# A change to a kernel

A Trainium2 kernel in raw Bass. Each change is traced through the code before it is run; then its result is given, and at the end why.

## The inputs

The reference program's inputs, by name, type and shape:

~~~text
dense_ctx: float32 [512, 16]
ids: int32 [512, 48]
tbl_0: float32 [1000, 32]
tbl_1: float32 [12500, 32]
tbl_2: float32 [1000, 32]
tbl_3: float32 [125000, 32]
tbl_4: float32 [1000, 32]
tbl_5: float32 [125000, 32]
tbl_6: float32 [1000, 32]
tbl_7: float32 [12500, 32]
tbl_8: float32 [12500, 32]
tbl_9: float32 [1000, 32]
tbl_10: float32 [1000, 32]
tbl_11: float32 [1000, 32]
tbl_12: float32 [125000, 32]
tbl_13: float32 [125000, 32]
tbl_14: float32 [1000, 32]
tbl_15: float32 [1250, 32]
tbl_16: float32 [125000, 32]
tbl_17: float32 [12500, 32]
tbl_18: float32 [1250, 32]
tbl_19: float32 [125000, 32]
tbl_20: float32 [1000, 32]
tbl_21: float32 [1000, 32]
tbl_22: float32 [1250, 32]
tbl_23: float32 [125000, 32]
tbl_24: float32 [12500, 32]
tbl_25: float32 [1000, 32]
tbl_26: float32 [12500, 32]
tbl_27: float32 [12500, 32]
tbl_28: float32 [1000, 32]
tbl_29: float32 [1000, 32]
tbl_30: float32 [1000, 32]
tbl_31: float32 [1000, 32]
tbl_32: float32 [1250, 32]
tbl_33: float32 [1000, 32]
tbl_34: float32 [1000, 32]
tbl_35: float32 [1000, 32]
tbl_36: float32 [1250, 32]
tbl_37: float32 [1000, 32]
tbl_38: float32 [1250, 32]
tbl_39: float32 [1000, 32]
tbl_40: float32 [1250, 32]
tbl_41: float32 [1250, 32]
tbl_42: float32 [1000, 32]
tbl_43: float32 [1000, 32]
tbl_44: float32 [1000, 32]
tbl_45: float32 [1000, 32]
tbl_46: float32 [1000, 32]
tbl_47: float32 [1000, 32]
W_top1: float32 [448, 512]
b_top1: float32 [512]
W_top2: float32 [512, 256]
b_top2: float32 [256]
W_top3: float32 [256, 1]
L0_rec_W1: float32 [2304, 128]
L0_rec_b1: float32 [128]
L0_rec_W2: float32 [6144, 128]
L0_rec_b2: float32 [128]
L0_rec_W3: float32 [6144, 128]
L0_rec_b3: float32 [128]
~~~

## The kernel

This version passes the check below. Parts that the changes do not touch are left out, as marked.

~~~python
from contextlib import ExitStack
import numpy as np
import concourse.bass as bass
import concourse.mybir as mybir
ROWS = [1000, 12500, 1000, 125000, 1000, 125000, 1000, 12500, 12500, 1000, 1000, 1000, 125000, 125000,
        1000, 1250, 125000, 12500, 1250, 125000, 1000, 1000, 1250, 125000, 12500, 1000, 12500, 12500,
        1000, 1000, 1000, 1000, 1250, 1000, 1000, 1000, 1250, 1000, 1250, 1000, 1250, 1250, 1000, 1000,
        1000, 1000, 1000, 1000]
F = len(ROWS)
E = 32
B = 512
P = 128
NB = B // P
TILES = NB * E
CTX = 16
SHIFTS = F // 2 + 1
PAIRS = F * (F + 1) // 2
KT = -(-PAIRS // P)
Z = KT * P
XW = F + SHIFTS - 1
Q = 4
BANKS = F // Q
RING = 6
HID1, HID2 = 512, 256
TAKES = "ADADAADADADA"
A_BANKS = [n for n in range(BANKS) if TAKES[n] == "A"]
D_BANKS = [n for n in range(BANKS) if TAKES[n] == "D"]
NA, ND = len(A_BANKS), len(D_BANKS)
PRODS, FMAS = Q * NA, Q * ND
SUMS = 7
FREED = {1: 1, 2: 1, 3: 2, 4: 2, 5: 4, 6: 6}
PAIR_BANK = (1, 0, 0)
EPI1, EPI2, EPI3 = 6, 9, 5
HALF_RANGE = 2.0 ** -13
TINY = 1e-30
EXPONENT = 0x7F800000
def build(nc, ids, tables, ctx_in, w_pair, w_pair_t, w2, w3, b_cin, wt1, bt1, wt2, bt2, wt3, out):
    f32, f16, i32, u32 = mybir.dt.float32, mybir.dt.float16, mybir.dt.int32, mybir.dt.uint32
    ALU, ACT, AX = mybir.AluOpType, mybir.ActivationFunctionType, mybir.AxisListType
    with ExitStack() as stack:
        def sb(name, shape, dt=f32):
            return stack.enter_context(nc.sbuf_tensor(name, shape, dt))
        def ps(name, shape, dt=f32):
            return stack.enter_context(nc.psum_tensor(name, shape, dt))
        def sem(name):
            return stack.enter_context(nc.semaphore(name))
        def wait(eng, s, value):
            if not (isinstance(value, int) and value <= 0):
                eng.wait_ge(s, value)
        ids_sb = sb("ids_sb", [P, NB, F], i32)
        emb = sb("emb", [P, NB, F, E])
        xx = sb("xx", [P, TILES, XW])
        work = sb("work", [P, NA * Q * P + 2 * Z])
        prods = work[:, 0:NA * Q * P].rearrange("p (a k o) -> p a (k o)", a=NA, k=Q)
        z = work[:, NA * Q * P:NA * Q * P + Z]
        zT = work[:, NA * Q * P + Z:NA * Q * P + 2 * Z].rearrange("p (t c) -> p t c", c=P)
        w1s = sb("w1s", [P, KT, P])
        w1b = sb("w1b", [P, KT, P])
        whi = [sb(f"whi{l}", [P, F * P], f16) for l in (2, 3)]
        wlo = [sb(f"wlo{l}", [P, F * P], f16) for l in (2, 3)]
        bcin = sb("bcin", [P, 3, P])
        brow = sb("brow", [1, 3 * P])
        ones = sb("ones", [1, P])
        eye32 = sb("eye32", [P, P])
        eye16 = sb("eye16", [P, P], f16)
# ... lines 66 to 68 left out
        xc = sb("xc", [P, 2, 2, F])
# ... lines 70 to 77 left out
        pre = [sb(f"pre{l}", [P, P]) for l in (1, 2, 3)]
# ... lines 79 to 88 left out
        bt1_sb = sb("bt1_sb", [P, HID1 // P])
        bt2_sb = sb("bt2_sb", [P, HID2 // P])
        y_sb = sb("y_sb", [1, B])
        h1 = xx[:, 0:29, :].rearrange("p t w -> p (t w)")[:, 0:4 * B].rearrange("p (c n) -> p c n", n=B)
        h2 = xx[:, 29:58, :].rearrange("p t w -> p (t w)")[:, 0:2 * B].rearrange("p (c n) -> p c n", n=B)
        raw = [xx[:, :, :].rearrange("p t w -> p (t w)")[:, 0:F * P], work[:, 0:F * P]]
        ybank = [ps(f"y{n}", [P, Q * P]) for n in range(RING)]
        misc = [ps(f"m{n}", [P, Q * P]) for n in range(2)]
        s_ids, s_in, s_top = sem("ids_loaded"), sem("small_loaded"), sem("top_loaded")
# ... lines 98 to 100 left out
        s_wchain, s_wpe, s_split = sem("weight_scale_steps"), sem("weight_scale_pe"), sem("weights_hi")
        s_setup = sem("setup_done")
        s_xx = sem("xx_tiles")
        s_z, s_zt, s_zts = sem("z_ready"), sem("zT_in_psum"), sem("zT_saved")
        s_l1 = sem("layer1_in_psum")
        s_epi = [sem(f"epilogue{l}_steps") for l in (1, 2, 3)]
        s_hi = [sem(f"hi{l}_ready") for l in (1, 2)]
        s_xt, s_xts = [sem(f"xT{l}_in_psum") for l in (1, 2)], [sem(f"xT{l}_saved") for l in (1, 2)]
# ... lines 109 to 114 left out
        s_tt, s_tts, s_low, s_h1p, s_h1, s_h2p, s_h2, s_yp, s_ys, s_out = (
            sem(n) for n in ("hT_in_psum", "hT_saved", "low_ready", "h1_in_psum", "h1_ready", "h2_in_psum",
                             "h2_ready", "y_in_psum", "y_ready", "y_stored"))
        def bank_done(eng, layer, tile, n):
            if TAKES[n] == "A":
                wait(eng, s_prod[layer], tile * PRODS + Q * (A_BANKS.index(n) + 1))
            else:
                wait(eng, s_fma[layer], tile * FMAS + Q * (D_BANKS.index(n) + 1))
        def steps(eng, step):
            for v in (-3, -2, -1, 0):
                step(v, v % 2)
            with eng.Fori(0, (TILES - 4) // 2) as pair:
                step(pair * 2 + 1, 1)
                step(pair * 2 + 2, 0)
            for v in (TILES - 3, TILES - 2, TILES - 1):
                step(v, v % 2)
        def active(tile):
            return not isinstance(tile, int) or 0 <= tile < TILES
        block = stack.enter_context(nc.Block())
        @block.sync
        def _(sp):
            sp.dma_start(ids_sb[:], ids.rearrange("(b p) f -> p b f", p=P)).then_inc(s_ids, 16)
            for l, w in enumerate((w2, w3)):
                for c in range(4):
                    n = F * P // 4
                    sp.dma_start(raw[l][:, c * n:(c + 1) * n], w[:, c * n:(c + 1) * n]).then_inc(s_w[l][c], 16)
            sp.dma_start(w1s[:], w_pair).then_inc(s_in, 16)
            sp.dma_start(w1b[:], w_pair_t).then_inc(s_in, 16)
            for l in range(3):
                sp.dma_start(brow[:, l * P:(l + 1) * P], b_cin[l].rearrange("(a n) -> a n", a=1)).then_inc(s_in, 16)
            sp.dma_start(low[:, :, F:F + CTX], ctx_in.rearrange("(b p) c -> p b c", p=P)).then_inc(s_top, 16)
            sp.dma_start(wt1_sb[0:F, 0, :], wt1[0:F, :]).then_inc(s_top, 16)
            sp.dma_start(wt1_sb[F:F + CTX, 0, :], wt1[F + 3 * P:F + 3 * P + CTX, :]).then_inc(s_top, 16)
            sp.dma_start(wt1_sb[:, 1:4, :], wt1[F:F + 3 * P, :].rearrange("(c p) n -> p c n", p=P)).then_inc(s_top, 16)
            sp.dma_start(wt2_sb[:], wt2.rearrange("(c p) n -> p c n", p=P)).then_inc(s_top, 16)
            with nc.allow_non_contiguous_dma(reason="a few hundred bias and weight scalars"):
                sp.dma_start(wt3_sb[:], wt3.rearrange("(c p) n -> p (c n)", p=P)).then_inc(s_top, 16)
                sp.dma_start(bt1_sb[:], bt1.rearrange("(c p) -> p c", p=P)).then_inc(s_top, 16)
                sp.dma_start(bt2_sb[:], bt2.rearrange("(c p) -> p c", p=P)).then_inc(s_top, 16)
            sp.wait_ge(s_ys, 1)
            sp.dma_start(out.rearrange("n a -> a n"), y_sb[:]).then_inc(s_out, 16)
            sp.wait_ge(s_out, 16)
        @block.gpsimd
        def _(pool):
            def gather(b, fields):
                for f in fields:
                    pool.indirect_dma_start(
                        emb[:, b, f, :], None, tables[f],
                        bass.IndirectOffsetOnAxis(ap=ids_sb[:, b, f:f + 1], axis=0)).then_inc(s_gather[b], 16)
            def spread(b, e0, n):
                t0 = b * E + e0
                src = emb[:, b, :, e0:e0 + n].rearrange("p f e -> p e f")
                pool.wait_ge(s_gather[b], 16 * F)
                pool.tensor_copy(xx[:, t0:t0 + n, 0:F], src).then_inc(s_xx, n // 2)
                pool.tensor_copy(xx[:, t0:t0 + n, F:XW], src[:, :, 0:XW - F]).then_inc(s_xx, n // 2)
            pool.wait_ge(s_ids, 16)
            gather(0, range(2))
            pool.memset(eye32[:], 0.0).then_inc(s_const, 1)
            pool.memset(eye16[:], 0.0).then_inc(s_const, 1)
            pool.memset(ones[:], 1.0).then_inc(s_const, 1)
            for l in range(3):
                pool.memset(pooled[:, :, l, :], 0.0).then_inc(s_pool[l], 1)
            pool.wait_ge(s_const, 3)
            for m in (eye32, eye16):
                pool.affine_select(out=m[:], in_=m[:], compare_op=ALU.not_equal, fill=1.0, base=0,
                                   pattern=[[-1, P]], channel_multiplier=1).then_inc(s_const, 1)
            gather(0, range(2, F))
            def sums(layer, tile, first):
                s, done = s_sum[layer], tile * SUMS
                a, b = part[:, 0, :], part[:, 1, :]
                def add(o, x, y):
                    pool.tensor_tensor(o, x, y, ALU.add).then_inc(s, 1)
                for w in first:
                    wait(pool, *w)
# ... lines 189 to 204 left out
            def over_e(l, tile, block_of, value):
                if not active(tile):
                    return
                wait(pool, s_epi[l], value)
                wait(pool, s_pool[l], tile + 1)
                dst = pooled[:, block_of, l, :]
                pool.tensor_tensor(dst, dst, r[l][:], ALU.add).then_inc(s_pool[l], 1)
            def step(v, b1, b2, b3):
                over_e(1, v, b2, v * EPI2 + 5)
                if active(v + 1):
                    sums(0, v + 1, [(s_sum[1], v * SUMS)] if active(v) else [])
                over_e(2, v - 1, b3, (v - 1) * EPI3 + 5)
                if active(v):
                    sums(1, v, [(s_sum[0], (v + 2) * SUMS)] if active(v + 1) else [])
                over_e(0, v + 2, b1, (v + 2) * EPI1 + 2)
            def run(v0, v1, b1, b2, b3):
                if isinstance(v0, int) and (v1 - v0 == 1 or v0 < 1):
                    for v in range(v0, v1):
                        step(v, b1, b2, b3)
                elif v1 > v0:
                    with pool.Fori(v0, v1) as v:
                        step(v, b1, b2, b3)
            for v in (-3, -2, -1):
                step(v, 0, 0, 0)
            step(0, 0, 0, 0)
            for b in range(NB):
# ... lines 231 to 250 left out
        def _(pe):
            pe.wait_ge(s_const, 5)
            pe.wait_ge(s_wchain, 9)
            nc.tensor.transpose(misc[0][0:1, 0:P], wmax[:, 8:9], eye32[:]).then_inc(s_wpe, 1)
            pe.wait_ge(s_wchain, 12)
            nc.tensor.matmul(misc[0][:, 0:1], ones[:], wmaxr[:, 2:3], start=True, stop=True).then_inc(s_wpe, 1)
            pe.wait_ge(s_in, 5 * 16)
            nc.tensor.matmul(misc[1][:, 0:3 * P], ones[:], brow[:], start=True, stop=True).then_inc(s_wpe, 1)
            pe.wait_ge(s_setup, 5)
            def transpose_pairs(t, g):
                if g == 0:
                    wait(pe, s_z, t + 1)
                elif g == 1:
                    wait(pe, s_epi[0], (t - 1) * EPI1 + 1)
                if g == 0 and active(t - 3):
                    wait(pe, s_xts[1], t - 2)
                elif g == 0:
                    wait(pe, s_xts[0], t - 1)
                elif g == 2:
                    wait(pe, s_zts, t * 3 + 2)
                ks = range(4 * g, min(4 * g + 4, KT))
                for k in ks:
                    ins = nc.tensor.transpose(misc[PAIR_BANK[g]][:, (k % 4) * P:(k % 4 + 1) * P],
                                              z[:, k * P:(k + 1) * P], eye32[:])
                ins.then_inc(s_zt, 1)
            def layer1(t, c):
                if c == 0:
                    wait(pe, s_zts, t * 3 + 3)
                for k in (2 * c, 2 * c + 1):
                    ins = nc.tensor.matmul(misc[0][:, 0:P], zT[:, k, :], w1s[:, k, :],
                                           start=k == 0, stop=k == KT - 1)
                if 2 * c + 2 == KT:
                    ins.then_inc(s_l1, 1)
            def transpose_x(l, t):
                wait(pe, s_hi[l], t + 1)
                wait(pe, s_epi[l], (t + 1) * (EPI1, EPI2)[l])
                dst = misc[1][:, 0:P].bitcast(f16)
                nc.tensor.transpose(dst[:, 0:P], hi[l][:], eye16[:])
                nc.tensor.transpose(dst[:, P:2 * P], lo[l][:], eye16[:]).then_inc(s_xt[l], 1)
            def y_item(layer, t, n):
                if n == 0:
                    wait(pe, s_xts[layer], t + 1)
                dst = ybank[n % RING]
                cols = slice(n * Q * P, (n + 1) * Q * P)
                for m, (a, w) in enumerate(((0, whi), (0, wlo), (1, whi))):
                    ins = nc.tensor.matmul(dst[:], xT[layer][:, a, :], w[layer][:, cols], start=m == 0, stop=m == 2)
                ins.then_inc(s_y[layer], 1)
            def step(v, parity):
                t0, t1, t2, t3 = v + 3, v + 2, v + 1, v
                for n in range(2 * BANKS):
                    if n in (11, 14, 20) and active(t0):
                        transpose_pairs(t0, (11, 14, 20).index(n))
                    if 2 <= n < 7 and active(t1):
                        layer1(t1, n - 2)
                    if n == 4 and active(t3):
                        if active(t2):
                            wait(pe, s_xts[0], t2 + 1)
                        else:
                            wait(pe, s_xts[1], t3)
                        transpose_x(1, t3)
                    if n == 18 and active(t1):
                        if active(t0):
                            wait(pe, s_zts, t0 * 3 + 1)
                        else:
                            wait(pe, s_xts[1], t3 + 1)
                        transpose_x(0, t1)
                    m = n % BANKS
                    if n < BANKS and active(t2):
                        if m >= RING:
                            bank_done(pe, 0, t2, m - RING)
                        elif active(t3 - 1):
                            bank_done(pe, 1, t3 - 1, m + RING)
                        else:
                            bank_done(pe, 0, t2 - 1, m + RING)
                        y_item(0, t2, m)
                    if n >= BANKS and active(t3):
                        if m >= RING:
                            bank_done(pe, 1, t3, m - RING)
                        elif active(t2):
                            bank_done(pe, 0, t2, m + RING)
                        else:
                            bank_done(pe, 1, t3 - 1, m + RING)
                        y_item(1, t3, m)
# ... lines 334 to 350 left out
            for step_, c in enumerate((1, 2, 3, 0)):
                pe.wait_ge(s_tts, step_ + 1)
                k = F + CTX if c == 0 else P
                for m in range(HID1 // P):
                    ins = nc.tensor.matmul(h1bank[m][:], wt1_sb[0:k, c, m * P:(m + 1) * P], hT[0:k, c, :],
                                           start=c == 1, stop=c == 0)
                    if c == 0:
                        ins.then_inc(s_h1p, 1)
            for c in range(HID1 // P):
                pe.wait_ge(s_h1, c + 1)
                for m in range(HID2 // P):
                    ins = nc.tensor.matmul(ybank[1 + m][:], wt2_sb[:, c, m * P:(m + 1) * P], h1[:, c, :],
                                           start=c == 0, stop=c == HID1 // P - 1)
            ins.then_inc(s_h2p, 1)
            for c in range(HID2 // P):
                pe.wait_ge(s_h2, c + 1)
                ins = nc.tensor.matmul(ybank[3][0:1, :], wt3_sb[:, c:c + 1], h2[:, c, :],
                                       start=c == 0, stop=c == HID2 // P - 1)
            ins.then_inc(s_yp, 1)
        @block.scalar
        def _(act):
            act.wait_ge(s_wchain, 14)
            for l in range(2):
                nc.scalar.activation(whi[l][:], raw[l], ACT.Copy, scale=wpow[:, 1:2]).then_inc(s_split, 1)
            act.wait_ge(s_setup, 5)
            def products(layer, t, n, free):
                a = A_BANKS.index(n)
                wait(act, s_y[layer], t * BANKS + n + 1)
                for w in free:
                    wait(act, *w)
                col = xc[:, parity_now[0], 1 - layer, :]
                for k in range(Q):
                    j = n * Q + k
                    nc.scalar.activation(prods[:, a, k * P:(k + 1) * P], ybank[n % RING][:, k * P:(k + 1) * P],
                                         ACT.Copy, scale=col[:, j:j + 1]).then_inc(s_prod[layer], 1)
            def free_of(layer, t, a):
                if a == 0:
                    return s_fma[layer], t * FMAS + Q
                return s_sum[layer], t * SUMS + FREED[a]
            def save_pairs(t, g):
                wait(act, s_zt, t * 3 + g + 1)
                if g == 0:
                    wait(act, s_l1, t)
                n = min(4, KT - 4 * g)
                nc.scalar.activation(zT[:, 4 * g:4 * g + n, :].rearrange("p t c -> p (t c)"),
                                     misc[PAIR_BANK[g]][:, 0:n * P], ACT.Copy).then_inc(s_zts, 1)
            def hi_part(l, t):
                wait(act, s_epi[l], t * (EPI1, EPI2)[l] + (5, 8)[l])
                wait(act, s_xt[l], t)
                nc.scalar.activation(hi[l][:], r[l][:], ACT.Copy, scale=sc[l][:]).then_inc(s_hi[l], 1)
            def save_x(l, t):
                wait(act, s_xt[l], t + 1)
                wait(act, s_y[l], t * BANKS)
                nc.scalar.activation(xT[l][:].rearrange("p a c -> p (a c)"), misc[1][:, 0:P].bitcast(f16),
                                     ACT.Copy).then_inc(s_xts[l], 1)
            parity_now = [0]
            def step(v, parity):
                t1, t2, t3 = v + 2, v + 1, v
                parity_now[0] = parity
                wait(act, s_xc, v + 2)
                for n in range(2 * BANKS):
                    if n < BANKS and active(t2) and TAKES[n] == "A":
                        a = A_BANKS.index(n)
                        products(0, t2, n, [free_of(1, t3 - 1, a) if active(t3 - 1) else free_of(0, t2 - 1, a)])
                    if n >= BANKS and active(t3) and TAKES[n - BANKS] == "A":
                        a = A_BANKS.index(n - BANKS)
                        products(1, t3, n - BANKS, [free_of(0, t2, a) if active(t2) else free_of(1, t3 - 1, a)])
                    if n == 5 and active(t3):
                        save_x(1, t3)
                    if n == 9 and active(t1):
                        hi_part(0, t1)
                    if n in (11, 14, 21) and active(t1 + 1):
                        save_pairs(t1 + 1, (11, 14, 21).index(n))
                    if n == 19 and active(t1):
                        save_x(0, t1)
                    if n == 22 and active(t2):
                        hi_part(1, t2)
            steps(act, step)
            for i, c in enumerate((1, 2, 3, 0)):
                k = F + CTX if c == 0 else P
                act.wait_ge(s_tt, i + 1)
                nc.scalar.activation(hT[0:k, c, :], ybank[c][0:k, :], ACT.Copy).then_inc(s_tts, 1)
            act.wait_ge(s_top, 8 * 16)
            h1bank = [ybank[4], ybank[5], misc[0], misc[1]]
            for m in range(HID1 // P):
                act.wait_ge(s_h1p, m + 1)
                nc.scalar.activation(h1[:, m, :], h1bank[m][:], ACT.Relu, bias=bt1_sb[:, m:m + 1]).then_inc(s_h1, 1)
            act.wait_ge(s_h2p, 1)
            for m in range(HID2 // P):
                nc.scalar.activation(h2[:, m, :], ybank[1 + m][:], ACT.Relu, bias=bt2_sb[:, m:m + 1]).then_inc(s_h2, 1)
            act.wait_ge(s_yp, 1)
            nc.scalar.activation(y_sb[:], ybank[3][0:1, :], ACT.Copy).then_inc(s_ys, 1)
        @block.vector
        def _(dve):
            for l in range(2):
                for c in range(4):
                    dve.wait_ge(s_w[l][c], 16)
                    n = F * P // 4
                    nc.vector.tensor_reduce(wmax[:, 4 * l + c:4 * l + c + 1], raw[l][:, c * n:(c + 1) * n], axis=AX.X,
                                            op=ALU.max, apply_absolute_value=True).then_inc(s_wchain, 1)
            dve.wait_ge(s_wchain, 8)
            nc.vector.tensor_reduce(wmax[:, 8:9], wmax[:, 0:8], axis=AX.X, op=ALU.max).then_inc(s_wchain, 1)
            dve.wait_ge(s_wpe, 1)
            nc.vector.tensor_reduce(wmaxr[:, 0:1], misc[0][0:1, 0:P], axis=AX.X, op=ALU.max).then_inc(s_wchain, 1)
            dve.wait_ge(s_wchain, 10)
            nc.vector.tensor_scalar(wmaxr[:, 1:2], wmaxr[:, 0:1], TINY, HALF_RANGE, ALU.max, ALU.mult).then_inc(s_wchain, 1)
            dve.wait_ge(s_wchain, 11)
            nc.vector.tensor_scalar(wmaxr[:, 2:3].bitcast(u32), wmaxr[:, 1:2].bitcast(u32), EXPONENT, None,
                                    ALU.bitwise_and).then_inc(s_wchain, 1)
            dve.wait_ge(s_wpe, 2)
            nc.vector.tensor_copy(wpow[:, 0:1], misc[0][:, 0:1]).then_inc(s_wchain, 1)
            dve.wait_ge(s_wchain, 13)
            nc.vector.reciprocal(wpow[:, 1:2], wpow[:, 0:1]).then_inc(s_wchain, 1)
            dve.wait_ge(s_wpe, 3)
            nc.vector.tensor_copy(bcin[:].rearrange("p l o -> p (l o)"), misc[1][:, 0:3 * P]).then_inc(s_setup, 1)
            dve.wait_ge(s_in, 5 * 16)
            nc.vector.tensor_tensor(w1s[:], w1s[:], w1b[:], ALU.add).then_inc(s_setup, 1)
            dve.wait_ge(s_wchain, 14)
            for l in range(2):
                dve.wait_ge(s_split, l + 1)
                nc.vector.scalar_tensor_tensor(wlo[l][:], raw[l], wpow[:, 1:2], whi[l][:], ALU.mult,
                                               ALU.subtract).then_inc(s_setup, 1)
            dve.wait_ge(s_setup, 4)
            nc.vector.memset(z[:, SHIFTS * F:Z], 0.0).then_inc(s_setup, 1)
            src = emb[:, 0].rearrange("p f e -> p e f")
            dve.wait_ge(s_gather[0], 16 * F)
            nc.vector.tensor_copy(xx[:, 0:E, 0:F], src).then_inc(s_xx, E // 2)
            nc.vector.tensor_copy(xx[:, 0:E, F:XW], src[:, :, 0:XW - F]).then_inc(s_xx, E // 2)
            dve.wait_ge(s_xx, E)
            def pair_products(t):
                wait(dve, s_xx, t + 1)
                wait(dve, s_zt, t * 3)
                row = xx[:, bass.ds(t, 1), :].rearrange("p a w -> p (a w)")
                base = row[:, 0:F]
                rep = bass.AP(base.tensor, base.offset, [base.ap[0], [0, SHIFTS], [1, F]])
                win = bass.AP(base.tensor, base.offset, [base.ap[0], [1, SHIFTS], [1, F]])
                nc.vector.tensor_tensor(z[:, 0:SHIFTS * F].rearrange("p (d i) -> p d i", i=F), rep, win,
                                        ALU.mult).then_inc(s_z, 1)
            def columns(v, parity):
                t3, t2 = v + 1, v + 2
                if not active(t3) and not active(t2):
                    return
                wait(dve, s_xx, (t2 if active(t2) else t3) + 1)
                wait(dve, s_prod[1], v * PRODS)
                wait(dve, s_prod[0], (v + 1) * PRODS)
                k0, k1 = (0 if active(t3) else 1), (2 if active(t2) else 1)
                nc.vector.tensor_scalar(xc[:, 1 - parity, k0:k1, :], xx[:, bass.ds(t3 + k0, k1 - k0), 0:F],
                                        wpow[:, 0:1], None, ALU.mult).then_inc(s_xc, 1)
            def fma(layer, t, q, parity):
                n, k = D_BANKS[q // Q], q % Q
                j = n * Q + k
                if k == 0:
                    wait(dve, s_y[layer], t * BANKS + n + 1)
                dst = acc[layer][:, k * P:(k + 1) * P]
                if q < Q:
                    wait(dve, s_prod[layer], t * PRODS + k + 1)
                    if k == 0:
                        wait(dve, s_epi[layer + 1], (t - 1) * (EPI2, EPI3)[layer] + 1)
                    add = prods[:, 0, k * P:(k + 1) * P]
                else:
                    wait(dve, s_fma[layer], t * FMAS + q - Q + 1)
                    add = dst
                nc.vector.scalar_tensor_tensor(dst, ybank[n % RING][:, k * P:(k + 1) * P],
                                               xc[:, parity, 1 - layer, j:j + 1], add, ALU.mult,
                                               ALU.add).then_inc(s_fma[layer], 1)
            def scale_steps(l, t, parity, s, done):
                def clamp():
                    wait(dve, s, done)
                    nc.vector.tensor_scalar(mx[l][:, 1:2], mx[l][:, 0:1], TINY, HALF_RANGE, ALU.max,
                                            ALU.mult).then_inc(s, 1)
                def mask():
                    wait(dve, s, done + 1)
                    nc.vector.tensor_scalar(mp[l][:, parity:parity + 1].bitcast(u32), mx[l][:, 1:2].bitcast(u32),
                                            EXPONENT, None, ALU.bitwise_and).then_inc(s, 1)
                def invert():
                    wait(dve, s, done + 2)
                    wait(dve, s_hi[l], t)
                    nc.vector.reciprocal(sc[l][:], mp[l][:, parity:parity + 1]).then_inc(s, 1)
                return [clamp, mask, invert]
            def relu_max(l, t, s, done):
                wait(dve, s, done)
                wait(dve, s_pool[l], t + 1)
                wait(dve, s_hi[l], t)
                nc.vector.tensor_scalar(r[l][:], pre[l][:], 0.0, None, ALU.max, ALU.max,
                                        accum_out=mx[l][:, 0:1]).then_inc(s, 1)
            def lo_part(l, t):
                n = (EPI1, EPI2)[l]
                wait(dve, s_hi[l], t + 1)
                wait(dve, s_xt[l], t)
                wait(dve, s_epi[l], t * n + n - 1)
                nc.vector.scalar_tensor_tensor(lo[l][:], r[l][:], sc[l][:], hi[l][:], ALU.mult,
                                               ALU.subtract).then_inc(s_epi[l], 1)
            def epilogue1(t, parity):
                s, done = s_epi[0], t * EPI1
                def bias():
                    wait(dve, s_l1, t + 1)
                    nc.vector.tensor_tensor(pre[0][:], misc[0][:, 0:P], bcin[:, 0, :], ALU.add).then_inc(s, 1)
                return [bias, lambda: relu_max(0, t, s, done + 1), *scale_steps(0, t, parity, s, done + 2)]
            def merge(layer, t, parity, s, done):
                def own():
                    wait(dve, s_fma[layer], (t + 1) * FMAS)
                    nc.vector.tensor_tensor(hs[layer][:], acc[layer][:, 0:2 * P], acc[layer][:, 2 * P:4 * P],
                                            ALU.add).then_inc(s, 1)
                def pools():
                    wait(dve, s_sum[layer], (t + 1) * SUMS)
                    wait(dve, s, done + 1)
                    nc.vector.tensor_tensor(hs[layer][:], hs[layer][:], half[layer][:], ALU.add).then_inc(s, 1)
                def last():
                    wait(dve, s, done + 2)
                    nc.vector.tensor_tensor(ssum[layer][:], hs[layer][:, 0:P], hs[layer][:, P:2 * P],
                                            ALU.add).then_inc(s, 1)
                def bias():
                    wait(dve, s, done + 3)
                    nc.vector.scalar_tensor_tensor(pre[layer + 1][:], ssum[layer][:], mp[layer][:, parity:parity + 1],
                                                   bcin[:, layer + 1, :], ALU.mult, ALU.add).then_inc(s, 1)
                return [own, pools, last, bias]
            def epilogue2(t, parity):
                s, done = s_epi[1], t * EPI2
                return [*merge(0, t, parity, s, done), lambda: relu_max(1, t, s, done + 4),
                        *scale_steps(1, t, parity, s, done + 5)]
            def epilogue3(t, parity):
                s, done = s_epi[2], t * EPI3
                def relu():
                    wait(dve, s, done + 4)
                    wait(dve, s_pool[2], t + 1)
                    nc.vector.tensor_scalar(r[2][:], pre[2][:], 0.0, None, ALU.max).then_inc(s, 1)
                return [*merge(1, t, parity, s, done), relu]
            def step(v, parity):
                t1, t2, t3 = v + 2, v + 1, v
                other = 1 - parity
                wait(dve, s_xc, v + 2)
                todo = []
                def bank(layer, t, n):
                    d = D_BANKS.index(n)
                    for k in range(Q):
                        if active(t):
                            fma(layer, t, d * Q + k, parity)
                        if todo:
                            todo.pop(0)()
                def flush():
                    while todo:
                        todo.pop(0)()
                for n in range(2 * BANKS):
                    if TAKES[n % BANKS] != "D":
                        continue
                    if n == 6 and active(t1):
                        todo += epilogue1(t1, parity)
                    if n == 8 and active(t3 - 1):
                        todo += epilogue3(t3 - 1, other)
                    if n == 18 and active(t2):
                        todo += epilogue2(t2, other)
                    bank(n // BANKS, (t2, t3)[n // BANKS], n % BANKS)
                    if n == 3 and active(t1 + 1):
                        pair_products(t1 + 1)
                    if n == 10:
                        flush()
                        if active(t1):
                            lo_part(0, t1)
                    if n == 13:
                        columns(v, parity)
                flush()
                if active(t2):
                    lo_part(1, t2)
            steps(dve, step)
            for chained in epilogue3(TILES - 1, 1):
                chained()
            nc.vector.tensor_reduce(low[:, :, 0:F], emb[:], axis=AX.X, op=ALU.add).then_inc(s_low, 1)
def pair_rows():
    pairs = [(i, (i + d) % F) for d in range(SHIFTS) for i in range(F)][:PAIRS]
    first = np.array([i * F + j for i, j in pairs])
    second = np.array([j * F + i for i, j in pairs])
    return first, second
def kernel(**inputs):
# ... lines 624 to 627 left out
    def given(name, a):
        a = np.ascontiguousarray(a)
        arrays[name] = a
        return nc.dram_tensor(name, a.shape, mybir.dt.from_np(a.dtype), kind="ExternalInput").ap()
    first, second = pair_rows()
    w1 = np.asarray(inputs["L0_rec_W1"])
    def by_tile(rows, off_diagonal):
        w = np.zeros((Z, P), w1.dtype)
        w[off_diagonal:PAIRS] = w1[rows[off_diagonal:]]
        return w.reshape(KT, P, P).transpose(1, 0, 2)
    ids = given("ids", inputs["ids"])
    tables = [given(f"tbl_{f}", inputs[f"tbl_{f}"]) for f in range(F)]
    args = [
        given("dense_ctx", inputs["dense_ctx"]),
        given("w_pair", by_tile(first, 0)),
        given("w_pair_t", by_tile(second, F)),
        given("w2", np.asarray(inputs["L0_rec_W2"]).reshape(P, F * P)),
        given("w3", np.asarray(inputs["L0_rec_W3"]).reshape(P, F * P)),
# ... lines 646 to 650 left out
    out = nc.dram_tensor("out", (B, 1), mybir.dt.float32, kind="ExternalOutput").ap()
# ... lines 652 to 655 left out
~~~

## The check

Each version is built for the chip and then run in the instruction-level simulator with its race detector on. The run must end, and the outputs must be finite and agree with the reference within bounds. A version can fail by a data race, a semaphore race, a deadlock, NaN or inf, wrong values, a read of memory that it has not written, or a refusal by the build. The simulator fills memory that was never written with NaN and refuses most reads of bytes that still belong to an earlier tile.

## Change 1, to the kernel above

~~~diff
--- before.py
+++ after.py
@@ -17,7 +17,6 @@
 PAIRS = F * (F + 1) // 2
 KT = -(-PAIRS // P)
 Z = KT * P
-XW = F + SHIFTS - 1
 Q = 4
 BANKS = F // Q
 RING = 6
@@ -30,11 +29,13 @@
 SUMS = 7
 FREED = {1: 1, 2: 1, 3: 2, 4: 2, 5: 4, 6: 6}
 PAIR_BANK = (1, 0, 0)
+EPI0 = 6
 EPI1, EPI2, EPI3 = 6, 9, 5
 HALF_RANGE = 2.0 ** -13
+TINY0 = 1e-15
 TINY = 1e-30
 EXPONENT = 0x7F800000
-def build(nc, ids, tables, ctx_in, w_pair, w_pair_t, w2, w3, b_cin, wt1, bt1, wt2, bt2, wt3, out):
+def build(nc, ids, tables, ctx_in, select, pairs_of, w_pair, w_pair_t, w2, w3, b_cin, wt1, bt1, wt2, bt2, wt3, out):
     f32, f16, i32, u32 = mybir.dt.float32, mybir.dt.float16, mybir.dt.int32, mybir.dt.uint32
     ALU, ACT, AX = mybir.AluOpType, mybir.ActivationFunctionType, mybir.AxisListType
     with ExitStack() as stack:
@@ -49,13 +50,19 @@
                 eng.wait_ge(s, value)
         ids_sb = sb("ids_sb", [P, NB, F], i32)
         emb = sb("emb", [P, NB, F, E])
-        xx = sb("xx", [P, TILES, XW])
-        work = sb("work", [P, NA * Q * P + 2 * Z])
+        xx = sb("xx", [P, TILES, F])
+        work = sb("work", [P, F * P])
         prods = work[:, 0:NA * Q * P].rearrange("p (a k o) -> p a (k o)", a=NA, k=Q)
-        z = work[:, NA * Q * P:NA * Q * P + Z]
-        zT = work[:, NA * Q * P + Z:NA * Q * P + 2 * Z].rearrange("p (t c) -> p t c", c=P)
+        zT = work[:, NA * Q * P:NA * Q * P + Z].rearrange("p (t c) -> p t c", c=P)
         w1s = sb("w1s", [P, KT, P])
         w1b = sb("w1b", [P, KT, P])
+        wsq = sb("wsq", [P, KT, P])
+        sel = sb("sel", [2 * F, Z], f16)
+        member = sb("member", [P, KT, F])
+        x0hl = sb("x0hl", [P, 2 * F], f16)
+        x0T = sb("x0T", [2 * F, P], f16)
+        mx0, sc0 = sb("mx0", [P, 2]), sb("sc0", [P, 1])
+        mp0, msq = sb("mp0", [P, 1]), sb("msq", [P, 2])
         whi = [sb(f"whi{l}", [P, F * P], f16) for l in (2, 3)]
         wlo = [sb(f"wlo{l}", [P, F * P], f16) for l in (2, 3)]
         bcin = sb("bcin", [P, 3, P])
@@ -89,9 +96,10 @@
         bt1_sb = sb("bt1_sb", [P, HID1 // P])
         bt2_sb = sb("bt2_sb", [P, HID2 // P])
         y_sb = sb("y_sb", [1, B])
-        h1 = xx[:, 0:29, :].rearrange("p t w -> p (t w)")[:, 0:4 * B].rearrange("p (c n) -> p c n", n=B)
-        h2 = xx[:, 29:58, :].rearrange("p t w -> p (t w)")[:, 0:2 * B].rearrange("p (c n) -> p c n", n=B)
-        raw = [xx[:, :, :].rearrange("p t w -> p (t w)")[:, 0:F * P], work[:, 0:F * P]]
+        flat = xx[:].rearrange("p t w -> p (t w)")
+        h1 = flat[:, 0:4 * B].rearrange("p (c n) -> p c n", n=B)
+        h2 = flat[:, 4 * B:6 * B].rearrange("p (c n) -> p c n", n=B)
+        raw = [flat, work[:]]
         ybank = [ps(f"y{n}", [P, Q * P]) for n in range(RING)]
         misc = [ps(f"m{n}", [P, Q * P]) for n in range(2)]
         s_ids, s_in, s_top = sem("ids_loaded"), sem("small_loaded"), sem("top_loaded")
@@ -101,7 +109,9 @@
         s_wchain, s_wpe, s_split = sem("weight_scale_steps"), sem("weight_scale_pe"), sem("weights_hi")
         s_setup = sem("setup_done")
         s_xx = sem("xx_tiles")
-        s_z, s_zt, s_zts = sem("z_ready"), sem("zT_in_psum"), sem("zT_saved")
+        s_epi0, s_x0hi = sem("x0_steps"), sem("x0_hi")
+        s_x0t, s_x0ts = sem("x0T_in_psum"), sem("x0T_saved")
+        s_zt, s_zts = sem("pair_sums_in_psum"), sem("squares_saved")
         s_l1 = sem("layer1_in_psum")
         s_epi = [sem(f"epilogue{l}_steps") for l in (1, 2, 3)]
         s_hi = [sem(f"hi{l}_ready") for l in (1, 2)]
@@ -121,12 +131,12 @@
             else:
                 wait(eng, s_fma[layer], tile * FMAS + Q * (D_BANKS.index(n) + 1))
         def steps(eng, step):
-            for v in (-3, -2, -1, 0):
+            for v in range(-4, 1):
                 step(v, v % 2)
-            with eng.Fori(0, (TILES - 4) // 2) as pair:
+            with eng.Fori(0, (TILES - 6) // 2) as pair:
                 step(pair * 2 + 1, 1)
                 step(pair * 2 + 2, 0)
-            for v in (TILES - 3, TILES - 2, TILES - 1):
+            for v in range(TILES - 5, TILES):
                 step(v, v % 2)
         def active(tile):
             return not isinstance(tile, int) or 0 <= tile < TILES
@@ -140,6 +150,8 @@
                     sp.dma_start(raw[l][:, c * n:(c + 1) * n], w[:, c * n:(c + 1) * n]).then_inc(s_w[l][c], 16)
             sp.dma_start(w1s[:], w_pair).then_inc(s_in, 16)
             sp.dma_start(w1b[:], w_pair_t).then_inc(s_in, 16)
+            sp.dma_start(sel[:], select).then_inc(s_in, 16)
+            sp.dma_start(member[:], pairs_of).then_inc(s_in, 16)
             for l in range(3):
                 sp.dma_start(brow[:, l * P:(l + 1) * P], b_cin[l].rearrange("(a n) -> a n", a=1)).then_inc(s_in, 16)
             sp.dma_start(low[:, :, F:F + CTX], ctx_in.rearrange("(b p) c -> p b c", p=P)).then_inc(s_top, 16)
@@ -165,8 +177,7 @@
                 t0 = b * E + e0
                 src = emb[:, b, :, e0:e0 + n].rearrange("p f e -> p e f")
                 pool.wait_ge(s_gather[b], 16 * F)
-                pool.tensor_copy(xx[:, t0:t0 + n, 0:F], src).then_inc(s_xx, n // 2)
-                pool.tensor_copy(xx[:, t0:t0 + n, F:XW], src[:, :, 0:XW - F]).then_inc(s_xx, n // 2)
+                pool.tensor_copy(xx[:, t0:t0 + n, :], src).then_inc(s_xx, n)
             pool.wait_ge(s_ids, 16)
             gather(0, range(2))
             pool.memset(eye32[:], 0.0).then_inc(s_const, 1)
@@ -224,7 +235,7 @@
                 elif v1 > v0:
                     with pool.Fori(v0, v1) as v:
                         step(v, b1, b2, b3)
-            for v in (-3, -2, -1):
+            for v in range(-4, 0):
                 step(v, 0, 0, 0)
             step(0, 0, 0, 0)
             for b in range(NB):
@@ -254,30 +265,35 @@
             nc.tensor.transpose(misc[0][0:1, 0:P], wmax[:, 8:9], eye32[:]).then_inc(s_wpe, 1)
             pe.wait_ge(s_wchain, 12)
             nc.tensor.matmul(misc[0][:, 0:1], ones[:], wmaxr[:, 2:3], start=True, stop=True).then_inc(s_wpe, 1)
-            pe.wait_ge(s_in, 5 * 16)
+            pe.wait_ge(s_in, 7 * 16)
             nc.tensor.matmul(misc[1][:, 0:3 * P], ones[:], brow[:], start=True, stop=True).then_inc(s_wpe, 1)
-            pe.wait_ge(s_setup, 5)
-            def transpose_pairs(t, g):
+            pe.wait_ge(s_setup, 2)
+            for k in range(KT):
+                ins = nc.tensor.matmul(misc[0][0:F, P:2 * P], member[:, k, :], w1s[:, k, :], start=k == 0, stop=k == KT - 1)
+            ins.then_inc(s_wpe, 1)
+            pe.wait_ge(s_setup, 6)
+            def transpose_x0(t):
+                wait(pe, s_epi0, (t + 1) * EPI0)
+                wait(pe, s_x0hi, t + 1)
+                wait(pe, s_xts[0], t - 1)
+                nc.tensor.transpose(misc[1][0:2 * F, 0:P // 2].bitcast(f16), x0hl[:], eye16[:]).then_inc(s_x0t, 1)
+            def pair_sums(t, g):
                 if g == 0:
-                    wait(pe, s_z, t + 1)
+                    wait(pe, s_x0ts, t + 1)
+                    wait(pe, s_xts[1], t - 2)
                 elif g == 1:
                     wait(pe, s_epi[0], (t - 1) * EPI1 + 1)
-                if g == 0 and active(t - 3):
-                    wait(pe, s_xts[1], t - 2)
-                elif g == 0:
-                    wait(pe, s_xts[0], t - 1)
-                elif g == 2:
+                else:
                     wait(pe, s_zts, t * 3 + 2)
-                ks = range(4 * g, min(4 * g + 4, KT))
-                for k in ks:
-                    ins = nc.tensor.transpose(misc[PAIR_BANK[g]][:, (k % 4) * P:(k % 4 + 1) * P],
-                                              z[:, k * P:(k + 1) * P], eye32[:])
+                for k in range(4 * g, min(4 * g + 4, KT)):
+                    ins = nc.tensor.matmul(misc[PAIR_BANK[g]][:, (k % 4) * P:(k % 4 + 1) * P],
+                                           sel[:, k * P:(k + 1) * P], x0T[:], start=True, stop=True)
                 ins.then_inc(s_zt, 1)
             def layer1(t, c):
                 if c == 0:
                     wait(pe, s_zts, t * 3 + 3)
                 for k in (2 * c, 2 * c + 1):
-                    ins = nc.tensor.matmul(misc[0][:, 0:P], zT[:, k, :], w1s[:, k, :],
+                    ins = nc.tensor.matmul(misc[0][:, 0:P], zT[:, k, :], wsq[:, k, :],
                                            start=k == 0, stop=k == KT - 1)
                 if 2 * c + 2 == KT:
                     ins.then_inc(s_l1, 1)
@@ -298,12 +314,16 @@
             def step(v, parity):
                 t0, t1, t2, t3 = v + 3, v + 2, v + 1, v
                 for n in range(2 * BANKS):
-                    if n in (11, 14, 20) and active(t0):
-                        transpose_pairs(t0, (11, 14, 20).index(n))
+                    if n == 0 and active(t0):
+                        transpose_x0(t0)
+                    if n in (12, 14, 20) and active(t0):
+                        pair_sums(t0, (12, 14, 20).index(n))
                     if 2 <= n < 7 and active(t1):
                         layer1(t1, n - 2)
-                    if n == 4 and active(t3):
-                        if active(t2):
+                    if n == 6 and active(t3):
+                        if active(t0):
+                            wait(pe, s_x0ts, t0 + 1)
+                        elif active(t2):
                             wait(pe, s_xts[0], t2 + 1)
                         else:
                             wait(pe, s_xts[1], t3)
@@ -372,7 +392,7 @@
             act.wait_ge(s_wchain, 14)
             for l in range(2):
                 nc.scalar.activation(whi[l][:], raw[l], ACT.Copy, scale=wpow[:, 1:2]).then_inc(s_split, 1)
-            act.wait_ge(s_setup, 5)
+            act.wait_ge(s_setup, 6)
             def products(layer, t, n, free):
                 a = A_BANKS.index(n)
                 wait(act, s_y[layer], t * BANKS + n + 1)
@@ -387,13 +407,22 @@
                 if a == 0:
                     return s_fma[layer], t * FMAS + Q
                 return s_sum[layer], t * SUMS + FREED[a]
-            def save_pairs(t, g):
+            def x0_hi(t):
+                wait(act, s_epi0, t * EPI0 + 4)
+                wait(act, s_x0t, t)
+                nc.scalar.activation(x0hl[:, 0:F], xx[:, bass.ds(t, 1), :].rearrange("p a f -> p (a f)"), ACT.Copy,
+                                     scale=sc0[:]).then_inc(s_x0hi, 1)
+            def save_x0(t):
+                wait(act, s_x0t, t + 1)
+                wait(act, s_zt, t * 3)
+                nc.scalar.activation(x0T[:], misc[1][0:2 * F, 0:P // 2].bitcast(f16), ACT.Copy).then_inc(s_x0ts, 1)
+            def square_pairs(t, g):
                 wait(act, s_zt, t * 3 + g + 1)
                 if g == 0:
                     wait(act, s_l1, t)
                 n = min(4, KT - 4 * g)
                 nc.scalar.activation(zT[:, 4 * g:4 * g + n, :].rearrange("p t c -> p (t c)"),
-                                     misc[PAIR_BANK[g]][:, 0:n * P], ACT.Copy).then_inc(s_zts, 1)
+                                     misc[PAIR_BANK[g]][:, 0:n * P], ACT.Square).then_inc(s_zts, 1)
             def hi_part(l, t):
                 wait(act, s_epi[l], t * (EPI1, EPI2)[l] + (5, 8)[l])
                 wait(act, s_xt[l], t)
@@ -415,12 +444,16 @@
                     if n >= BANKS and active(t3) and TAKES[n - BANKS] == "A":
                         a = A_BANKS.index(n - BANKS)
                         products(1, t3, n - BANKS, [free_of(0, t2, a) if active(t2) else free_of(1, t3 - 1, a)])
-                    if n == 5 and active(t3):
+                    if n == 0 and active(t1 + 1):
+                        save_x0(t1 + 1)
+                    if n == 16 and active(t1 + 2):
+                        x0_hi(t1 + 2)
+                    if n == 6 and active(t3):
                         save_x(1, t3)
                     if n == 9 and active(t1):
                         hi_part(0, t1)
-                    if n in (11, 14, 21) and active(t1 + 1):
-                        save_pairs(t1 + 1, (11, 14, 21).index(n))
+                    if n in (12, 14, 21) and active(t1 + 1):
+                        square_pairs(t1 + 1, (12, 14, 21).index(n))
                     if n == 19 and active(t1):
                         save_x(0, t1)
                     if n == 22 and active(t2):
@@ -463,29 +496,50 @@
             nc.vector.reciprocal(wpow[:, 1:2], wpow[:, 0:1]).then_inc(s_wchain, 1)
             dve.wait_ge(s_wpe, 3)
             nc.vector.tensor_copy(bcin[:].rearrange("p l o -> p (l o)"), misc[1][:, 0:3 * P]).then_inc(s_setup, 1)
-            dve.wait_ge(s_in, 5 * 16)
+            dve.wait_ge(s_in, 7 * 16)
             nc.vector.tensor_tensor(w1s[:], w1s[:], w1b[:], ALU.add).then_inc(s_setup, 1)
             dve.wait_ge(s_wchain, 14)
             for l in range(2):
                 dve.wait_ge(s_split, l + 1)
                 nc.vector.scalar_tensor_tensor(wlo[l][:], raw[l], wpow[:, 1:2], whi[l][:], ALU.mult,
                                                ALU.subtract).then_inc(s_setup, 1)
-            dve.wait_ge(s_setup, 4)
-            nc.vector.memset(z[:, SHIFTS * F:Z], 0.0).then_inc(s_setup, 1)
-            src = emb[:, 0].rearrange("p f e -> p e f")
+            nc.vector.tensor_scalar(wsq[:], w1s[:], 0.5, None, ALU.mult).then_inc(s_setup, 1)
+            dve.wait_ge(s_wpe, 4)
+            dve.wait_ge(s_setup, 5)
+            nc.vector.scalar_tensor_tensor(wsq[0:F, 0, :], misc[0][0:F, P:2 * P], -0.5, w1s[0:F, 0, :], ALU.mult,
+                                           ALU.add).then_inc(s_setup, 1)
             dve.wait_ge(s_gather[0], 16 * F)
-            nc.vector.tensor_copy(xx[:, 0:E, 0:F], src).then_inc(s_xx, E // 2)
-            nc.vector.tensor_copy(xx[:, 0:E, F:XW], src[:, :, 0:XW - F]).then_inc(s_xx, E // 2)
-            dve.wait_ge(s_xx, E)
-            def pair_products(t):
-                wait(dve, s_xx, t + 1)
-                wait(dve, s_zt, t * 3)
-                row = xx[:, bass.ds(t, 1), :].rearrange("p a w -> p (a w)")
-                base = row[:, 0:F]
-                rep = bass.AP(base.tensor, base.offset, [base.ap[0], [0, SHIFTS], [1, F]])
-                win = bass.AP(base.tensor, base.offset, [base.ap[0], [1, SHIFTS], [1, F]])
-                nc.vector.tensor_tensor(z[:, 0:SHIFTS * F].rearrange("p (d i) -> p d i", i=F), rep, win,
-                                        ALU.mult).then_inc(s_z, 1)
+            for e0, e1 in ((0, 4), (4, E)):
+                nc.vector.tensor_copy(xx[:, e0:e1, :], emb[:, 0, :, e0:e1].rearrange("p f e -> p e f")).then_inc(
+                    s_xx, e1 - e0)
+            def row(t):
+                return xx[:, bass.ds(t, 1), :].rearrange("p a f -> p (a f)")
+            def x0_scale(t, parity):
+                s, done = s_epi0, t * EPI0
+                def largest():
+                    wait(dve, s_xx, t + 1)
+                    nc.vector.tensor_reduce(mx0[:, 0:1], row(t), axis=AX.X, op=ALU.max,
+                                            apply_absolute_value=True).then_inc(s, 1)
+                def clamp():
+                    wait(dve, s, done + 1)
+                    nc.vector.tensor_scalar(mx0[:, 1:2], mx0[:, 0:1], TINY0, HALF_RANGE, ALU.max, ALU.mult).then_inc(s, 1)
+                def mask():
+                    wait(dve, s, done + 2)
+                    nc.vector.tensor_scalar(mp0[:].bitcast(u32), mx0[:, 1:2].bitcast(u32), EXPONENT, None,
+                                            ALU.bitwise_and).then_inc(s, 1)
+                def invert():
+                    wait(dve, s, done + 3)
+                    wait(dve, s_x0hi, t)
+                    nc.vector.reciprocal(sc0[:], mp0[:]).then_inc(s, 1)
+                def square():
+                    nc.vector.tensor_tensor(msq[:, parity:parity + 1], mp0[:], mp0[:], ALU.mult).then_inc(s, 1)
+                return [largest, clamp, mask, invert, square]
+            def x0_lo(t):
+                wait(dve, s_x0hi, t + 1)
+                wait(dve, s_x0t, t)
+                wait(dve, s_epi0, t * EPI0 + 5)
+                nc.vector.scalar_tensor_tensor(x0hl[:, F:2 * F], row(t), sc0[:], x0hl[:, 0:F], ALU.mult,
+                                               ALU.subtract).then_inc(s_epi0, 1)
             def columns(v, parity):
                 t3, t2 = v + 1, v + 2
                 if not active(t3) and not active(t2):
@@ -494,7 +548,7 @@
                 wait(dve, s_prod[1], v * PRODS)
                 wait(dve, s_prod[0], (v + 1) * PRODS)
                 k0, k1 = (0 if active(t3) else 1), (2 if active(t2) else 1)
-                nc.vector.tensor_scalar(xc[:, 1 - parity, k0:k1, :], xx[:, bass.ds(t3 + k0, k1 - k0), 0:F],
+                nc.vector.tensor_scalar(xc[:, 1 - parity, k0:k1, :], xx[:, bass.ds(t3 + k0, k1 - k0), :],
                                         wpow[:, 0:1], None, ALU.mult).then_inc(s_xc, 1)
             def fma(layer, t, q, parity):
                 n, k = D_BANKS[q // Q], q % Q
@@ -544,7 +598,9 @@
                 s, done = s_epi[0], t * EPI1
                 def bias():
                     wait(dve, s_l1, t + 1)
-                    nc.vector.tensor_tensor(pre[0][:], misc[0][:, 0:P], bcin[:, 0, :], ALU.add).then_inc(s, 1)
+                    wait(dve, s_epi0, t * EPI0 + 5)
+                    nc.vector.scalar_tensor_tensor(pre[0][:], misc[0][:, 0:P], msq[:, parity:parity + 1],
+                                                   bcin[:, 0, :], ALU.mult, ALU.add).then_inc(s, 1)
                 return [bias, lambda: relu_max(0, t, s, done + 1), *scale_steps(0, t, parity, s, done + 2)]
             def merge(layer, t, parity, s, done):
                 def own():
@@ -597,11 +653,15 @@
                         todo += epilogue1(t1, parity)
                     if n == 8 and active(t3 - 1):
                         todo += epilogue3(t3 - 1, other)
+                    if n == 13 and active(t1 + 2):
+                        todo += x0_scale(t1 + 2, parity)
+                    if n == 18:
+                        flush()
                     if n == 18 and active(t2):
                         todo += epilogue2(t2, other)
                     bank(n // BANKS, (t2, t3)[n // BANKS], n % BANKS)
-                    if n == 3 and active(t1 + 1):
-                        pair_products(t1 + 1)
+                    if n == 18 and active(t1 + 2):
+                        x0_lo(t1 + 2)
                     if n == 10:
                         flush()
                         if active(t1):
@@ -635,10 +695,17 @@
         w = np.zeros((Z, P), w1.dtype)
         w[off_diagonal:PAIRS] = w1[rows[off_diagonal:]]
         return w.reshape(KT, P, P).transpose(1, 0, 2)
+    members = np.zeros((F, Z), np.float16)
+    members[first // F, np.arange(PAIRS)] = 1
+    members[first % F, np.arange(PAIRS)] = 1
+    distinct = members.astype(np.float32)
+    distinct[:, :F] = 0
     ids = given("ids", inputs["ids"])
     tables = [given(f"tbl_{f}", inputs[f"tbl_{f}"]) for f in range(F)]
     args = [
         given("dense_ctx", inputs["dense_ctx"]),
+        given("select", np.concatenate([members, members])),
+        given("pairs_of", distinct.T.reshape(KT, P, F).transpose(1, 0, 2)),
         given("w_pair", by_tile(first, 0)),
         given("w_pair_t", by_tile(second, F)),
         given("w2", np.asarray(inputs["L0_rec_W2"]).reshape(P, F * P)),
~~~

### Trace

1. Hunks in order.
- Constants: `XW` goes; `EPI0 = 6` and `TINY0 = 1e-15` come.
- `build` takes `select` and `pairs_of`.
- Buffers: `xx` becomes [128,128,48], `work` [128,6144]; `z` goes; `wsq`, `sel`, `member`, `x0hl`, `x0T`, `mx0`, `sc0`, `mp0`, `msq` come. `h1`, `h2` and `raw[0]` are re-cut from `flat`.
- Semaphores: `s_z` goes; `s_epi0`, `s_x0hi`, `s_x0t`, `s_x0ts` come.
- `steps` runs -4..0, a loop, then 123..127.
- Sync: two more loads on `s_in`.
- Pool: one copy per spread; prologue from -4.
- PE: a setup matmul group in `misc[0]`, `transpose_x0`, `pair_sums`, and `transpose_x(1)` moved to n == 6.
- ACT: `x0_hi`, `save_x0`, `square_pairs`.
- DVE: setup of `wsq`, `x0_scale`, `x0_lo`, `msq` in `bias`; `pair_products` removed.
- Host: `members` and `distinct`.

2. Shapes and space. F = 48, PAIRS = 1176, KT = 10, Z = 1280, NA = 7, ND = 5. `work` is 6144 wide; `prods` takes 3584 and `zT` 1280, so 4864 fits. `xx` is 128·48 = 6144 columns, exactly `raw[0]`. `h1` uses 0:2048, `h2` 2048:3072. `xx` loses 128·24·4 = 12288 bytes; `wsq` 5120, `sel` 2560, `member` 1920 and under 600 for the rest come to less. Space shrinks.

3. Arithmetic. Off-diagonal: 0.5·w·(xi+xj)² = w·xi·xj + 0.5·w·(xi²+xj²). The diagonal rows become `w1s - 0.5 * sum`, with `distinct[:, :F] = 0` keeping the diagonal out of that sum. Padding rows have zero weight and zero selection. Scaled x stays below 16384, inside f16. `TINY0`·2^-13 masks to 2^-63, whose square is 2^-126, still normal. The values are right.

4. Operands. `sel[:, ...]` [96,128] and `x0T` [96,128] are both f16, with an fp32 [128,128] output. The transpose writes [96,128] f16 into 64 words of `misc[1]`, contiguous and even. The `wsq` fix has a single PSUM input. `s_in` counts w1s, w1b, sel, member and three rows of bias: 7·16. All legal.

5. Setup on DVE, in program order: reciprocal (`s_wchain` 14), bcin copy (`s_setup` 1), `tensor_tensor(w1s[:], w1s[:], w1b[:], ALU.add)` (`s_setup` 2), `wait_ge(s_wchain, 14)`, two `wlo` instructions behind `wait_ge(s_split, l + 1)` (3 and 4), then `tensor_scalar(wsq[:], w1s[:], 0.5, ...)` (5). The last one reads what the add wrote. Does any wait between them imply `s_setup >= 2`?
- `s_wchain` 14 comes from the reciprocal, before the add.
- `s_split` 1 and 2 come from ACT, which waited only for `s_wchain` 14, also before the add.
- The old `dve.wait_ge(s_setup, 4)` stood after the two `wlo` instructions and is removed; its replacement `dve.wait_ge(s_setup, 5)` stands after the `wsq` read.
- `dve.wait_ge(s_wpe, 4)`, which would carry PE's `s_setup` 2, also stands after it.
So no semaphore orders this same-engine read after write. The Trainium skill's VectorE page says the DRAIN does not make such a read safe, and that a semaphore or one intervening DVE op removes the staleness seen. Two `wlo` operations intervene, so the chip would probably read good data; by semaphores alone the pair is unordered.

6. How does the rest of the kernel treat this case? `dve.wait_ge(s_wchain, 14)` before `wlo` guards `wpow` with two instructions between writer and reader; `s_wchain` 8, 10 and 11 guard neighbours; `fma` waits for its own `s_fma`. The kernel consistently puts a wait on same-engine reads. The `wsq` read of `w1s` departs from that.

7. Rest of setup. PE's member matmuls wait for `s_setup` 2, after DVE's reads of both misc banks. The `wsq` fix waits for `s_wpe` 4 and `s_setup` 5, so its `w1s` and `wsq` operands are covered. `xx` overwrites `raw[0]` after `s_setup` 5, past both `wlo` reads. These are ordered.

8. x0 chain, tile 0. DVE step -4 queues five steps at n = 13; four run there, `square` at 15. ACT `x0_hi(0)` at n = 16 waits for 4; `x0_lo(0)` at n = 18 waits for `s_x0hi` 1 and `s_epi0` 5. PE at step -3 n = 0 waits for 6. Middle, v = 50: `x0_hi(54)` waits for `s_x0t` 54, met by `transpose_x0(53)` at n = 0. Last: v = 123 handles tile 127. No cycle appears. `square` has no wait of its own, but `invert` waited for `done + 3`, after `mask`. `msq` parity: tile t is written at step t-4, read at t-2 n = 6, overwritten at t-2 n = 13 or later, behind `relu_max`'s wait.

9. `misc[1]` on PE in step v: n = 0 `transpose_x0(v+3)` waits for `s_xts[0]` v+2, the previous user; n = 6 waits for `s_x0ts`; n = 12 waits for `s_xts[1]` v+1; n = 18 waits for `s_zts` 3·t0+1. At v = -2 the first wait is vacuous, yet `pair_sums(0, 2)` already waited for `s_zts` 2, so the bank was read. At v = 125 to 127 the `elif` arms name the last user. `misc[0]`: g = 1 waits for the `bias` of t-1. Banks are clean.

10. `s_xx`: DVE adds 4, then 28, in queue order; `largest` waits for t+1. The lines of Pool's later spreads are left out and not judged. The removed `s_z` wait goes with `z` itself; `save_x0` keeps `s_zt` at t·3 for `x0T`.

11. Weighing. Values, shapes, banks and the step loop hold. The one place without a closing line is `wsq` reading `w1s`: it is met during setup, on every schedule, and a detector that counts same-engine completion only through semaphores would report it. If it takes DVE order or the two intervening instructions as enough, the version should pass. The kernel's own waits point to the stricter rule, so a data race is forecast.

Verdict before the run: it fails with a data race (chance of passing: 38 in 100).

### Result

The version failed with a data race.

~~~text
RaceCondition: Single-core race (core 0)
READ(w1s) without proper synchronization with prior op WRITE(w1s) which is DVE instruction #16, but this READ is only synchronized with DVE instructions through #14.
Prior Instruction I-7179 : DVE TensorTensor wait:S[small_loaded]>=112 out=[dt.float32@w1s_set:[[1280, 128], [1, 1280]]] in=[dt.float32@w1s_set:[[1280, 128], [1, 1280]], dt.float32@w1b_set:[[1280, 128], [1, 1280]]] op=AluOpType.add  update:S[setup_done]++1
Current Instruction I-7185 : DVE TensorScalarPtr out=[dt.float32@wsq_set:[[1280, 128], [1, 1280]]] in=[dt.float32@w1s_set:[[1280, 128], [1, 1280]], 0.5] op0=AluOpType.mult reverse0=False op1=AluOpType.bypass reverse1=False apply_transpose=False is_tensor_scalar_addr=False is_scalar_tensor_tensor=False is_tensor_tensor_scan=False negate_second_output=False  update:S[setup_done]++1
~~~

## Trying a fix

Step 5 found it: `w1s` is written by DVE instruction #16, the add raising `setup_done` to 2, while the `wsq` read I-7185 is covered only through #14, the reciprocal behind `s_wchain` 14. A count of 4 must precede that read; no other printed place shows the slip.

~~~diff
--- before.py
+++ after.py
@@ -504,4 +504,5 @@
                 nc.vector.scalar_tensor_tensor(wlo[l][:], raw[l], wpow[:, 1:2], whi[l][:], ALU.mult,
                                                ALU.subtract).then_inc(s_setup, 1)
+            dve.wait_ge(s_setup, 4)
             nc.vector.tensor_scalar(wsq[:], w1s[:], 0.5, None, ALU.mult).then_inc(s_setup, 1)
             dve.wait_ge(s_wpe, 4)
~~~

The bias copy, the add and both `wlo` instructions raise `s_setup` to exactly 4 before the new wait, so it is reachable and counts the write of `w1s`. No total, buffer or later wait changes: 5 and 6 still follow. The remaining risk is a fault that setup hid, above all in Pool's left-out spreading lines, which must supply tiles one step earlier. The printed x0 chain and bank order hold, so passing is favoured. Chance of passing: 80 in 100.

The patched version passed the check.

The pass confirms the missing order on `w1s` as the fault, and no second one showed, so the worry about Pool's left-out lines, a guess, did not come true. The patch cures the fault for the check; it was not run on a chip. It adds more order than needed: the try says that a count of 4 must precede the read, but by the code 2 would cover the add, while 4 also counts both `wlo` instructions.

## Why change 1 failed

The rule, from the message: a Vector-engine read of bytes the same engine wrote counts as ordered only by a wait that covers the write or an explicit drain; queue order and instructions in between do not count. Before change 1 no later DVE instruction read `w1s`, and PE read it behind `pe.wait_ge(s_setup, 5)`.

On a chip. Only the checker objects to this; by the code and the pages no harm to the result on a chip follows (not run).

The trace in hindsight. The forecast was right, by the right cause; step 5 decided it. One detail of step 9 is off, with no effect on the verdict: it credits the `elif` arms at v = 125 to 127, but at v = 127 both `active(t0)` and `active(t2)` are false and the `else` arm runs, waiting for `s_xts[1]` at 127, which also names the last user.

Step 11 left open whether the checker takes DVE queue order or two intervening instructions as enough; the message settles that it takes neither. The pass of the patched version is consistent with steps 8 and 9, which found no cycle and clean banks. Step 10 left Pool's later spreads unjudged, since their lines are left out, and said so.

To carry over. When a change adds a Vector-engine read of bytes that the same engine wrote, or moves or removes a wait before such a read, check that an explicit drain stands between the two or that some wait before the read covers the write, by the writer's own increment or by that of a later compute instruction of that engine, directly or through another engine; instructions in between did not count for this checker.
